# A change to a kernel

A Trainium2 kernel in raw Bass. Each change is traced through the code before it is run; then its result is given, and at the end why.

## The inputs

From the reference program:

~~~python
kernel_name = 'mk_seq_postln_d1_jaxref_r4_0c1eed'
~~~

The reference program's inputs, by name, type and shape:

~~~text
L0_attn_x: float32 [2, 2048, 256]
L0_attn_Wd: float32 [256, 256]
L0_attn_bd: float32 [256]
L0_attn_Wi: float32 [256, 256]
L0_attn_bi: float32 [256]
L0_attn_gamma: float32 [256]
L0_attn_beta: float32 [256]
L0_ffn_Wg: float32 [8, 256]
L0_ffn_routing_bias: float32 [8]
L0_ffn_W1: float32 [8, 682, 256]
L0_ffn_W2: float32 [8, 682, 256]
L0_ffn_W3: float32 [8, 256, 682]
L0_ffn_Ws1: float32 [682, 256]
L0_ffn_Ws2: float32 [682, 256]
L0_ffn_Ws3: float32 [256, 682]
~~~

## The kernel

This version passes the check below. Parts that the changes do not touch are left out, as marked.

~~~python
from contextlib import ExitStack
import numpy as np
import concourse.bass as bass
from concourse import mybir
P = 128
ALU = mybir.AluOpType
ACT = mybir.ActivationFunctionType
F32 = mybir.dt.float32
F16 = mybir.dt.float16
U32 = mybir.dt.uint32
AX_X = mybir.AxisListType.X
I32 = mybir.dt.int32
# ... lines 13 to 15 left out
TB = 256
JB = TB // P
# ... lines 18 to 33 left out
def build(nc, xT, x_tok, small, wpack, out):
# ... lines 35 to 40 left out
    FC, REM, KD = dims(H, D)
    NC = FC + 1
# ... lines 43 to 46 left out
    NS = N // TB
# ... lines 48 to 53 left out
    DW = NC * D
    HVS = 4
    SLOTS = 3
# ... lines 57 to 79 left out
    assert HVS == 4 and NC == 6
# ... lines 81 to 89 left out
    with ctx:
        def sb(name, shape, dt):
            return ctx.enter_context(nc.sbuf_tensor(name, shape, dt))
        def sem(name):
            return ctx.enter_context(nc.semaphore(name))
# ... lines 95 to 162 left out
        xb = ([sb(f"xb{n}", [P, 2 * KD, TB], F16) for n in range(2)]
              + [sb(f"xb_odd{n}", [P, 2 * KD, TB], F16) for n in range(2)]
              + [sb(f"xb_tail{n}", [P, 2 * KD, TL], F16) for n in range(2)])
        sil = sb("sil", [P, SLOTS, TL], F32)
        g32 = sb("g32", [P, SLOTS, TL], F32)
        g_hi = sb("g_hi", [P, NC, TL], F16)
# ... lines 169 to 181 left out
        psC = ctx.enter_context(nc.psum_tensor("psC", [P, 2, 512], F32))
# ... lines 183 to 193 left out
        pool_steps = sem("pool_steps")
        convert_steps = sem("convert_steps")
        products_ready = sem("products_ready")
        products_read = sem("products_read")
        table_loaded = sem("table_loaded")
        dve_steps = sem("dve_steps")
        u_filled = [sem(f"u_filled{b}") for b in range(B)]
        residual_ready = sem("residual_ready")
        half_beta_ready = sem("half_beta_ready")
        shared_high_ready = sem("shared_high_ready")
        shared_low_ready = sem("shared_low_ready")
        states_ready = sem("states_ready")
        states_turned = sem("states_turned")
        states_read = sem("states_read")
        moments1_ready = sem("moments1_ready")
        moments2_ready = sem("moments2_ready")
        rstd1_ready = sem("rstd1_ready")
        rstd2_ready = sem("rstd2_ready")
        first_normed = sem("first_normed")
        y_ready = sem("y_ready")
        y_high_ready = sem("y_high_ready")
        y_low_ready = sem("y_low_ready")
        sums_ready = sem("sums_ready")
        centring_steps = sem("centring_steps")
        turned_weights_ready = sem("turned_weights_ready")
        beta_summed = sem("beta_summed")
        beta_part_ready = sem("beta_part_ready")
        parts_summed = sem("parts_summed")
        parts_copied = sem("parts_copied")
        parts_turned = sem("parts_turned")
        parts_ready = sem("parts_ready")
        gate_steps = sem("gate_steps")
        logits_ready = sem("logits_ready")
        shifted_ready = sem("shifted_ready")
        exps_ready = sem("exps_ready")
        early_steps = sem("early_steps")
        route_steps = sem("route_steps")
        mask_ready = sem("mask_ready")
        ranks_ready = sem("ranks_ready")
        blocks_ready = sem("blocks_ready")
        places_ready = sem("places_ready")
        pad_places_ready = sem("pad_places_ready")
        payload_ready = sem("payload_ready")
        scattered = [[sem(f"scattered{k}_{i}") for i in range(FLIGHT if k == 0 else 2)] for k in range(K)]
        pads_written = [sem(f"pads_written{e}") for e in range(E)]
        weight_set_ready = sem("weight_set_ready")
        first_high_ready = sem("first_high_ready")
        first_low_ready = sem("first_low_ready")
        rows_marked = sem("rows_marked")
        sets_free = sem("sets_free")
        xb_loaded = sem("xb_loaded")
        row_weights_loaded = sem("row_weights_loaded")
        spare_filled = sem("spare_filled")
        up_ready = sem("up_ready")
        silu_ready = sem("silu_ready")
        gated_ready = sem("gated_ready")
        gated_high_ready = sem("gated_high_ready")
        high_doubled = sem("high_doubled")
        gated_low_ready = sem("gated_low_ready")
        down_ready = sem("down_ready")
        down_read = sem("down_read")
        rows_stored = sem("rows_stored")
        rows_gathered = [sem(f"rows_gathered{q}") for q in range(GS)]
        lot_ready = sem("lot_ready")
        norm_steps = sem("norm_steps")
        groups_normed = sem("groups_normed")
        last_normed = sem("last_normed")
        pool_moments_ready = sem("pool_moments_ready")
        pool_lot_steps = sem("pool_lot_steps")
        pool_lot_ready = sem("pool_lot_ready")
        out_stored = sem("out_stored")
        def two_groups(rows):
            return rows.rearrange("p j d -> p d j")
        def pair_stats(stats, q):
            return stats[:, JB * q:JB * (q + 1), :].rearrange("p j c -> p (j c)")
        def chunk_bank(c, T):
            return c % HVS if T <= TB else 2 * (c % 2)
        def second_product(c, T):
            bank = chunk_bank(c, T)
            return psA[:, bank, TB:TB + T] if T <= TB else psA[:, bank + 1, 0:T]
# ... lines 274 to 281 stand in the diff
        beta = sm[:, OB:OB + D]
        rb = sm[:, OR:OR + E]
        bd = sm[:, OC:OC + 2]
        bi = sm[:, OC + 2:OC + 4]
        wg = sm[:, OGW:OGW + KD * E]
        gamma_cols = sm[:, OGC:OGC + KD]
        beta_cols = sm[:, OGC + KD:OGC + 2 * KD]
        HALF = 2 * KD * P
        wdi = sm[:, OW:SM].rearrange("p (m w k e) -> p m w k e", m=KD, w=2, k=KD)
        NCONST = 15
        WARM = 10
        steps = range(NSTEP)
        MP = MW // 4
        pieces = [(a * MP, MP) for a in range(4)] + [(MW, DW // 2), (MW + DW // 2, DW // 2)]
        UP_PIECES = 4
        def parts_of(w, a, m):
            return [(wa[w][:, i, a:a + m] if a < MW else w3[w][:, i, a - MW:a - MW + m]) for i in range(2)]
        def whole(a, m):
            return m if a + m < MW + DW else m - D
        LOW_ORDER = [*range(0, NSTEP, B), *range(1, NSTEP, B)]
        def low_rank(s):
            return LOW_ORDER.index(s) + 1
        def step_of(n):
            return B * (n % (NT // B) // JT) + n // (NT // B)
        def tok(s):
            return (s % B) * (N // B) + s // B * TT
        def counted(eng, sem_, value):
            eng.wait_ge(sem_, value)
            eng.sem_inc(passed, 1)
        def one_row(ap, t):
            return ap[:, bass.ds(t, 1), :].rearrange("p a d -> p (a d)")
        def one(ap, t):
            return ap[:, bass.ds(t, 1), :].rearrange("p a d -> p (a d)")
        moves_rows = (nc.sync, nc.scalar)
        def expert_row(eng, e):
            word = eng.value_load(blocks[0:1, bass.ds(e, 1)], min_val=1, max_val=(NG + 1) * FIELD ** 2 - 1)
            groups = eng.snap(word & (FIELD - 1), min_val=1, max_val=NT)
            first = eng.snap((word >> FIELD_BITS) & (FIELD - 1), min_val=0, max_val=NR)
            group = eng.snap(word >> (2 * FIELD_BITS), min_val=0, max_val=NG) if eng in moves_rows else None
            return eng.snap(groups >> 1), eng.snap(groups & 1), first, group
        def pair_rows(eng, p):
            if eng in moves_rows:
                return [expert_row(eng, 2 * p + w) for w in range(2)]
            word = eng.value_load(pairs[0:1, bass.ds(p, 1)], min_val=1, max_val=(NT + 1) * FIELD ** 2 - 1)
            first = eng.snap(word & (FIELD - 1), min_val=0, max_val=NR)
            n = [eng.snap((word >> FIELD_BITS) & (FIELD - 1), min_val=1, max_val=NT),
                 eng.snap(word >> (2 * FIELD_BITS), min_val=1, max_val=NT)]
            return [(eng.snap(n[0] >> 1), eng.snap(n[0] & 1), first, None),
                    (eng.snap(n[1] >> 1), eng.snap(n[1] & 1), eng.snap(first + ((n[0] + 1) >> 1)), None)]
        def early_slot(i):
            return 4 + (SA - i) % 2
        def late_slot(i):
            return (i - S1) % 2
        def expert_blocks(eng, w, row, run):
            full, odd, first, group = row
            turns = eng.snap((full + 1) >> 1)
            def rows_from(n):
                return None if group is None else group + JB * n
            with eng.If(full > 0):
                with eng.Fori(0, turns) as i:
                    run(TB, first + 2 * i, rows_from(2 * i), 2 * w)
                    left = eng.snap(full - 2 * i)
                    with eng.If(left > 1):
                        run(TB, first + (2 * i + 1), rows_from(2 * i + 1), 2 * w + 1)
            with eng.If(odd > 0):
                run(TL, eng.snap(first + full), None if group is None else eng.snap(group + JB * full), 4 + w)
        def blocks_until(eng, e):
            full, odd, first, _ = expert_row(eng, e)
            return eng.snap(eng.snap(first + full) + odd)
        FINISH = [[S1 + q for q in OWN[i]] + list(range(sum(EXTRA[:i]), sum(EXTRA[:i + 1]))) for i in range(S2)]
        LOTS = [i for i in range(S2) if FINISH[i]]
        POOL_LOT = len(LOTS) - 2
        ORDER = []
        for i in range(S2):
            ORDER += [q for q in dict.fromkeys([S1 + i] + FINISH[i]) if q not in ORDER]
        assert sorted(ORDER) == list(range(NS))
        def experts(eng, run, first=None):
            with eng.Fori(0, E // 2) as p:
                pair = pair_rows(eng, p)
                for w in range(2):
                    if first:
# ... lines 363 to 365 left out
        def _(sp):
# ... lines 367 to 376 left out
            def room_for(b):
                if not isinstance(b, int):
                    counted(sp, xb_loaded, LOADS * b)
                    counted(sp, up_ready, NC * (b - 1))
# ... lines 381 to 383 left out
                if b > 1:
                    sp.wait_ge(up_ready, NC * (b - 1))
# ... lines 386 to 453 left out
        def _(pool):
# ... lines 455 to 478 left out
            pool.sem_inc(gated_low_ready, SLOTS)
# ... lines 480 to 694 left out
        def _(act):
# ... lines 696 to 721 left out
            def copy_sums(s):
# ... lines 723 to 725 left out
                act.activation(part_rows[:, :], psC[:, 0, P * (s % B):P * (s % B + 1)], ACT.Identity,
                               bias=beta_part[:, 0:1]).then_inc(parts_copied, 1)
            def copy_parts(s):
# ... lines 729 to 731 left out
                act.activation(parts[:, s % B, :, :],
                               psC[:, 1, P * (s % B):P * (s % B + 1)]
# ... lines 734 to 740 left out
            def chunk_steps(g, T):
                def silu(c):
                    act.wait_ge(up_ready, NC * g + c + 1)
                    act.wait_ge(gated_ready, NC * g + c + 1 - SLOTS + HVS)
                    n = P if c < FC else R2
                    r0 = 0 if c < FC else R2
                    act.activation(sil[r0:r0 + n, c % SLOTS, 0:T], psA[0:n, chunk_bank(c, T), 0:T], ACT.Silu,
                                   scale=1.0 / (XS * WS)).then_inc(silu_ready, 1)
                def high(c):
                    act.wait_ge(gated_ready, NC * g + c + 1 + HVS)
                    n = P if c < FC else R2
                    act.activation(g_hi[0:n, c, 0:T], gated_rows(g, c, 0, n, T), ACT.Copy).then_inc(gated_high_ready, 1)
                    if c == FC:
                        act.wait_ge(gated_high_ready, NC * g + c + 1)
# ... lines 755 to 760 left out
            act.activation(beta_part[:, 0:1], psC[:, 1, 3 * P:3 * P + 1], ACT.Copy).then_inc(beta_part_ready, 1)
# ... lines 762 to 789 left out
            def ffn_block(g, T=TB, beside=None):
                silu, high = chunk_steps(g, T)
                silu(0)
                for c in range(1, NC):
# ... lines 794 to 797 left out
                high(NC - 1)
# ... lines 799 to 854 left out
            def store(lot):
# ... lines 856 to 860 left out
                for run in [[q for q in pairs if q >= S1], [q for q in pairs if q < S1]]:
                    if run:
                        q, m = run[0], len(run)
                        act.dma_start(out[q * TB:(q + m) * TB, :].rearrange("(j p) d -> p j d", p=P),
# ... lines 865 to 879 left out
        def _(pe):
# ... lines 881 to 918 left out
            def weight_sums(n):
                if n:
                    pe.wait_ge(centring_steps, KD + 1)
                for k in range(KD):
                    rhs = centred[:, k * E:(k + 1) * E] if n else wg[:, k * E:(k + 1) * E]
                    last = pe.matmul(psC[:, 1, 2 * P + n * E:2 * P + (n + 1) * E], ones32[:, :], rhs,
                                     start=(k == 0), stop=(k == KD - 1))
                last.then_inc(sums_ready, 1)
            def beta_sum():
                pe.wait_ge(turned_weights_ready, 1)
                for k in range(KD):
                    for j in range(JT):
                        last = pe.matmul(psC[Q * j:Q * (j + 1), 1, 3 * P:3 * P + 1], turned_weights[:, 0, k, :],
                                         half_beta_cols[:, k:k + 1], start=(k == 0), stop=(k == KD - 1))
                last.then_inc(beta_summed, 1)
            def gate_sums(s):
# ... lines 935 to 937 left out
                for n, src in enumerate((xt[s % XT], st[b])):
                    for k in range(KD):
                        for j in range(JT):
                            last = pe.matmul(psC[Q * j:Q * (j + 1), 0, P * b:P * (b + 1)],
# ... lines 942 to 944 left out
            def turn_parts(s):
# ... lines 946 to 948 left out
                pe.transpose(psC[:, 1, P * (s % B):P * (s % B + 1)], part_rows[:, :], ident[:, :])\
                    .then_inc(parts_turned, 1)
            def ranks():
                pe.wait_ge(mask_ready, 1)
                m = mask_h[:, :, :].rearrange("p t e -> p (t e)")
                pe.matmul(psC[:, 1, 0:NT * E], tri[:, :], m, start=True, stop=True)
                pe.matmul(psC[:, 1, NT * E:2 * NT * E], ones[:, :], m, start=True, stop=True).then_inc(ranks_ready, 1)
            def up(w, g, chunks, T=TB, slot=0, beside=None):
# ... lines 957 to 964 left out
                for c in chunks:
                    if T <= TB:
                        before = c - 4 if c >= 4 else (c + 4 if c + 4 < NC else c) - NC
                    else:
                        before = c - 2 if c >= 2 else (-1 if c == 0 else TAIL_BANK - NC)
                    pe.wait_ge(gated_ready, NC * g + before + 1 + HVS)
                    if c == (TAIL_BANK if T <= TB else TAIL_BANK // 2):
# ... lines 972 to 978 left out
            def down(w, g, T=TB):
                W3 = w3[w][:, :, :].rearrange("p s (c d) -> p s c d", d=D)
                for c in range(NC):
                    pe.wait_ge(gated_low_ready, NC * g + c + 1 + SLOTS)
# ... lines 983 to 993 left out
            def ffn_block(w, g, T=TB, slot=0, between=None, beside=None):
                up(w, g, range(NC), T, slot, beside)
# ... lines 996 to 1032 left out
            def expert_turns(w, beside):
                with pe.If_lt(first_of[w][pe.engine], past_of[w][pe.engine]):
                    first = pe.snap(first_of[w], donate=True, min_val=SA, max_val=SA + NR)
                    past = pe.snap(past_of[w], donate=True, min_val=SA, max_val=SA + NR)
                    with pe.Fori(first, past, 2) as g:
                        ffn_block(w, g, TB, 2 * w, beside=beside)
                        odd = pe.snap(g + 1)
                        with pe.If(odd < past):
                            ffn_block(w, odd, TB, 2 * w + 1, beside=beside)
# ... lines 1042 to 1045 left out
            for _ in range(WARM - 1):
                pe.matmul(psC[:, 0, :], ones[:, :], zeros[:, 0:D].bitcast(F16), start=True, stop=True)
# ... lines 1048 to 1089 left out
            assert E // 2 <= NC
# ... lines 1091 to 1106 left out
        def _(dve):
# ... lines 1108 to 1175 left out
            def shared_low(i):
# ... lines 1177 to 1182 left out
                if full < m:
                    dve.wait_ge(shared_low_ready, i + 1)
                    for r, end in MIXED:
                        dve.tensor_copy(lo[r:end, full:m], hi[r:end, full:m]).then_inc(shared_low_ready, 1)
            def centre_first():
                dve.wait_ge(sums_ready, 1)
                for k in range(KD):
                    c.add(dve.scalar_tensor_tensor(turned_weights[:, 0, k, 0:E], psC[:, 1, 2 * P:2 * P + E], -1.0 / D,
# ... lines 1191 to 1196 left out
            def centre_second():
# ... lines 1198 to 1200 left out
                for k in range(KD):
                    ins = dve.scalar_tensor_tensor(turned_weights[:, 1, k, E:2 * E], psC[:, 1, 2 * P + E:2 * P + 2 * E],
# ... lines 1203 to 1242 left out
            def count():
                dve.wait_ge(mask_ready, 1)
                dve.wait_ge(ranks_ready, 1)
                t.add(dve.tensor_copy(tot[:, :, :], psC[:, 1, NT * E:2 * NT * E].rearrange("p (t e) -> p e t", e=E)))
                t.wait()
                t.add(dve.tensor_tensor_scan(inc[:, :, :].rearrange(flat), seg[:, :, :].rearrange(flat),
                                             tot[:, :, :].rearrange(flat), 0.0, ALU.mult, ALU.add))
                t.wait()
                t.add(dve.tensor_scalar(cnt_i[:, 0, :], inc[:, :, NT - 1], 1.0, P - 1.0, ALU.mult, ALU.add))
                t.wait()
                t.add(dve.tensor_single_scalar(cnt_i[:, 1, :], cnt_i[:, 0, :], P.bit_length() - 1,
                                               ALU.logical_shift_right))
                t.wait()
                t.add(dve.tensor_scalar(ngroup, cnt_i[:, 1, :], float(JB), None, ALU.max))
                t.wait()
                t.add(dve.tensor_tensor_scan(upto, one8[:, :], ngroup, 0.0, ALU.mult, ALU.add))
                t.wait()
                t.add(dve.tensor_tensor(start, upto, ngroup, ALU.subtract))
                t.add(dve.tensor_tensor(inc[:, :, :], tot[:, :, :], inc[:, :, :], ALU.subtract))
                t.wait()
            def block_counts():
                t.add(dve.tensor_copy(cnt_i[:, 2, :], ngroup))
                t.wait()
                t.add(dve.tensor_single_scalar(cnt_i[:, 1, :], cnt_i[:, 2, :], 1, ALU.logical_shift_right))
                t.wait()
                t.add(dve.tensor_copy(nblock, cnt_i[:, 1, :]))
                t.wait()
                t.add(dve.scalar_tensor_tensor(turns, nblock, 2.0 * JB, ngroup, ALU.mult, ALU.subtract))
                t.add(dve.tensor_tensor_scan(b_upto, one8[:, :], nblock, 0.0, ALU.mult, ALU.add))
                t.wait()
                t.add(dve.tensor_tensor(b_upto, b_upto, nblock, ALU.subtract))
            def block_words():
                t.wait()
                both = turns.rearrange("p (q w) -> p q w", w=2)
                t.add(dve.scalar_tensor_tensor(pair_n[:, :], both[:, :, 1], float(FIELD), both[:, :, 0],
                                               ALU.mult, ALU.add))
                t.add(dve.scalar_tensor_tensor(nblock, start, float(FIELD), b_upto, ALU.mult, ALU.add))
                t.wait()
                t.add(dve.scalar_tensor_tensor(pairs[:, :], pair_n[:, :], float(FIELD),
                                               b_upto.rearrange("p (q w) -> p q w", w=2)[:, :, 0],
                                               ALU.mult, ALU.add))
                t.wait()
                dve.scalar_tensor_tensor(blocks[:, :], nblock, float(FIELD), turns, ALU.mult, ALU.add)\
                    .then_inc(blocks_ready, 1)
            def place_keys():
                t.add(dve.scalar_tensor_tensor(inc[:, :, :], start.unsqueeze(2).to_broadcast([P, E, NT]), -float(P),
                                               inc[:, :, :], ALU.mult, ALU.add))
                t.wait()
                t.add(dve.tensor_tensor(key[:, :, :], inc[:, :, :].rearrange("p e t -> p t e"),
                                        psC[:, 1, 0:NT * E].rearrange("p (t e) -> p t e", e=E), ALU.subtract))
                t.wait()
                t.add(dve.scalar_tensor_tensor(key[:, :, :], key[:, :, :], BIG, mask_h[:, :, :], ALU.add, ALU.mult))
                t.wait()
            def largest_keys(lo, hi):
                for n in range(lo, hi):
                    ins = dve.max(top[:, n, :], key[:, n, :])
                t.add(ins)
            def places():
                t.wait()
                dve.tensor_scalar(place[:, :, :], top[:, :, 0:K].rearrange("p t k -> p k t"), -1.0, BIG,
                                  ALU.mult, ALU.add).then_inc(places_ready, 1)
            def pads():
                t.add(dve.scalar_tensor_tensor(tail, start, float(P), cnt_i[:, 0, :], ALU.mult, ALU.add))
                t.add(dve.tensor_scalar(limit, upto, float(P), None, ALU.mult))
                t.wait()
                t.add(dve.scalar_tensor_tensor(pad[:, :, :], tail.unsqueeze(2).to_broadcast([P, E, JB]), 1.0 - P,
                                               iota_r[:, :].unsqueeze(1).to_broadcast([P, E, JB]), ALU.add, ALU.add))
                t.wait()
                t.add(dve.tensor_tensor(past_limit[:, :, :], pad[:, :, :],
                                        limit.unsqueeze(2).to_broadcast([P, E, JB]), ALU.is_ge))
                t.wait()
                dve.scalar_tensor_tensor(pad_at[:, :, :], past_limit[:, :, :], BIG, pad[:, :, :], ALU.mult, ALU.add)\
                    .then_inc(pad_places_ready, 1)
            def first_low(i):
                a, m = pieces[i]
                hi, lo = parts_of(0, a, m)
                dve.wait_ge(first_high_ready, i + 1)
                if i == 0:
                    dve.wait_ge(sets_free, 1)
                full = whole(a, m)
                dve.scalar_tensor_tensor(lo, stage[:, a:a + m], WS, hi, ALU.mult, ALU.subtract)\
                    .then_inc(first_low_ready, 1)
                if full < m:
                    dve.wait_ge(first_low_ready, i + 1)
                    for r, end in MIXED:
# ... lines 1328 to 1334 stand in the diff
                    dve.scalar_tensor_tensor(gated_rows(g, c, 0, n, T), src, 1.0 / (XS * WS),
                                             sil[r0:r0 + n, c % SLOTS, 0:T], ALU.mult, ALU.mult).then_inc(gated_ready, 1)
                def low(c):
                    dve.wait_ge(gated_high_ready, NC * g + c + 1)
                    if c < FC:
                        rows = [(g_lo[:, c, 0:T], 0, P)]
                    else:
                        rows = [(g_hi[R2:R2 + Q, c, 0:T], 0, Q), (g_hi[Q:REM, c, 0:T], Q, REM)]
                    for dst, r, end in rows:
                        last = dve.tensor_tensor(dst, gated_rows(g, c, r, end, T), g_hi[r:end, c, 0:T], ALU.subtract)
                    last.then_inc(gated_low_ready, 1)
                return gated, low
            def ffn_block(g, T=TB, beside=None):
                gated, low = chunk_steps(g, T)
                for c in range(NC):
                    gated(c)
                    if beside:
                        beside(c)
                    if c:
                        low(c - 1)
                low(NC - 1)
                if beside:
                    beside(NC)
            gated_first, low_first = chunk_steps(0, TL)
            def add_shared(g, tiles):
                dve.wait_ge(down_ready, g + 1)
                for j, n in enumerate(tiles):
                    ins = dve.scalar_tensor_tensor(one(y, n), down_sum(j), 1.0 / WS, one(y, n), ALU.mult, ALU.add)
                ins.then_inc(down_read, 1)
            t = Tally(dve, dve_steps)
            dve.wait_ge(wdi_loaded[0], 16)
            centre_first()
            centre_second()
            dve.wait_ge(consts_ready, NCONST)
            for s, m in ((0, 0), (0, 1), (1, 0)):
                scan(s, m)
            dve.wait_ge(small_loaded, 16)
            for s in steps:
                first_norm(s)
                if s - 1 in (0, 2):
                    low_rows(s - 1)
                if s + 2 < NSTEP:
                    scan(s + 2, 0)
                if 1 <= s <= len(pieces):
                    shared_low(s - 1)
                if s == EARLY:
                    gated_first(0)
                    gated_first(1)
            early = Tally(dve, early_steps)
            late = Tally(dve, route_steps)
            t = early
            def routed_beside(g):
                def step(c):
                    if g == 1 and c == 0:
                        largest_late()
                        choose(EARLY_CHOSEN, MID_CHOSEN)
                    elif g == 1 and c == 1:
                        choose(MID_CHOSEN, NT)
                        mark_chosen()
                    elif g == 1 and c in (2, 3):
                        low_half(4, c - 2)
                        if c == 3:
                            shift()
                    elif g == 1 and c == 4:
                        count()
                    elif g == 1 and c == NC:
                        place_keys()
                    elif g == 2 and c < 2:
                        largest_keys(c * NT // 2, (c + 1) * NT // 2)
                        if c == 1:
                            places()
                    elif g == 2 and c == 2:
                        weigh()
                    elif g == 2 and c == 4:
                        block_counts()
                    elif g == 2 and c == NC:
                        first_low(0)
                    elif g == 3 and c < 2:
                        low_half(6, c)
                    elif g == 3 and c < 4:
# ... lines 1415 to 1417 left out
                    elif g == 3 and c == NC:
# ... lines 1419 to 1428 left out
                    elif g == 5 and c == NC:
# ... lines 1430 to 1513 left out
def pack(a):
    x = np.asarray(a["L0_attn_x"])
    B, T, D = x.shape
# ... lines 1517 to 1533 left out
    FC, REM, KD = dims(H, D)
# ... lines 1535 to 1561 left out
~~~

## The check

Each version is built for the chip and then run in the instruction-level simulator with its race detector on. The run must end, and the outputs must be finite and agree with the reference within bounds. A version can fail by a data race, a semaphore race, a deadlock, NaN or inf, wrong values, a read of memory that it has not written, or a refusal by the build. The simulator fills memory that was never written with NaN and refuses most reads of bytes that still belong to an earlier tile.

## Change 1, to the kernel above

~~~diff
--- before.py
+++ after.py
@@ -274,8 +274,10 @@
         def down_sum(j):
             return psB[:, j, 0:D] if j < JB else psA[:, TAIL_BANK, 0:D]
         def gated_rows(g, c, r, end, T):
-            if isinstance(g, int) and g < 2 or c % SLOTS == 0:
+            if isinstance(g, int) and g < 2 or c % SLOTS == 0 and T > TB:
                 return g32[r:end, c % SLOTS, 0:T]
+            if c % SLOTS == 0:
+                return psC[r:end, 0, TB:TB + T]
             return psC[r:end, c % SLOTS - 1, 0:T]
         block = ctx.enter_context(nc.Block())
         gamma = sm[:, OG:OG + D]
@@ -1328,7 +1330,7 @@
                         dve.tensor_copy(lo[r:end, full:m], hi[r:end, full:m]).then_inc(first_low_ready, 1)
             def chunk_steps(g, T):
                 def gated(c):
-                    dve.wait_ge(gated_low_ready, NC * g + c + 1)
+                    dve.wait_ge(gated_low_ready, NC * g + c + 1 + (1 if c == 0 and T <= TB else 0))
                     dve.wait_ge(silu_ready, NC * g + c + 1)
                     r0, n = (0, P) if c < FC else (R2, R2)
                     src = second_product(c, T) if c < FC else psA[R2:P, chunk_bank(c, T), 0:T]
~~~

### Trace

1. Diff by hunk.
 - Hunk 1, `gated_rows`: for `g` not a Python int below 2, `c % SLOTS == 0` (c = 0 and 3) and `T <= TB`, the rows move from SBUF `g32[..., 0, 0:T]` to `psC[r:end, 0, TB:TB + T]`. T > TB and g of 0 or 1 keep g32.
 - Hunk 2, `gated(c)`: for c = 0 with T <= TB, the `gated_low_ready` threshold rises by one.

2. Layout. psC is `[P, 2, 512]` F32, so each index of dim 1 is one 2 KiB bank; columns 256 to 511 fit and T = 256 stays in bounds. With SLOTS = 3 and NC = 6, the chunks of a 256-wide block now go: c = 0 bank 0 upper half, c = 1 bank 0 lower half, c = 2 bank 1, c = 3 bank 0 upper, c = 4 bank 0 lower, c = 5 bank 1. Before, c = 0 and 3 were in SBUF, so consecutive chunks never shared a PSUM bank.

3. Operand legality. `gated` writes fp32 from one PSUM input (`second_product`) and SBUF `sil`; `low` reads one PSUM input and SBUF g_hi; `high` is a ScalarE read of PSUM. VectorE may take at most one PSUM tensor input, and both instructions keep to that. Only c < FC is affected (c = 0, 3, FC = 5), so the split rows of the last chunk do not move. Legal.

4. Can the raised wait hang? `gated_low_ready` starts at SLOTS = 3 from `pool.sem_inc(gated_low_ready, SLOTS)`. For c = 0 of a 256-wide block g the threshold is NC * g + 0 + 1 + 1, meaning NC * g - 1 completed lows, global chunks 0 to NC * g - 2. The last of them is c = 4 of block g - 1. The VectorE order in `ffn_block` has `low(4)` and `low(5)` issued before the next block's `gated(0)`, so the count reaches NC * g + 3. No deadlock, and the threshold stays below what arrives.

5. Across blocks: does the new c = 0 write meet a reader of bank 0 from the block before? The last readers are ScalarE's `high(3)` and `high(4)`; VectorE's own `low(3)` and `low(4)` are among the lows that the threshold of step 4 waits for. `low(4)` waits `gated_high_ready >= NC * g + 5`, on the same queue ahead of the next `gated(0)`. Both ScalarE reads have ended by then. Older users of bank 0 (gate sums, `copy_sums`) precede routing, and chunk 1 of block 2 already wrote that bank in the passing version. This boundary is ordered.

6. Within a 256-wide block with g >= 2, first trip. VectorE runs gated(0), gated(1), low(0), gated(2), low(1), and so on, from `gated(c)` followed by `if c: low(c - 1)`. gated(1) waits `gated_low_ready >= NC * g + 1 + 1` (lows up to c = 4 of block g - 1, already in) and `silu_ready >= NC * g + 2`. In a 256-wide block it then writes psC bank 0, columns 0 to 255. ScalarE's `high(0)` waits `gated_ready >= NC * g + 0 + 1 + HVS` and reads bank 0, columns 256 to 511, all 128 partitions. Does anything put high(0) before gated(1)? The only wait that names high(0)'s completion is low(0)'s `gated_high_ready >= NC * g + 1`, and low(0) is issued after gated(1).

7. Could `silu_ready` close it? That needs ScalarE to run high(0) before silu(1). Lines 794 to 797 of its loop are left out. VectorE's loop suggests the other way: it lets `gated(c)` go one ahead of `low(c - 1)`. With silu(1) ahead of high(0), gated(1) and high(0) become ready at about the same time.

8. Middle trips. gated(3) follows low(1) on the queue, so high(1) in bank 0 has ended; gated(2) is in bank 1 against high(1) in bank 0, and is clear. gated(4) (bank 0) follows low(2) and waits lows up to chunk 1; high(3) reads bank 0 with only low(3) waiting for it, and low(3) is issued after gated(4). So the pattern of step 6 repeats at c = 4. Last trip: gated(5) is in bank 1 against high(4) in bank 0, and is clear.

9. Is a disjoint half of a bank safe? The Trainium skill (PSUM page) states that ScalarE and VectorE on one bank and the same 32-partition quadrants collide even at disjoint columns. The hardware does not arbitrate. The added wait covers only c = 0.

10. Weighing: legality, bounds, the count and the block boundary close. The pairs high(0) with gated(1), and high(3) with gated(4), share bank 0 with no printed ordering. The forecast is a PSUM bank conflict, reported as a data race, in the first 256-wide block with g >= 2; the remaining doubt is ScalarE's hidden loop order.

Verdict before the run: it fails with a data race (chance of passing: 22 in 100).

### Result

The version failed with a data race.

~~~text
PsumBankConflict: PSUM bank conflict (core 0): DVE WRITE(psC) and the earlier Activation READ(psC) both use PSUM bank 6, partitions 0-31, and nothing orders them: the earlier instruction is Activation instruction #186 and engine DVE is only synchronized with Activation instructions through #185.
Prior Instruction I-4453 : ACT Activation wait:S[gated_ready]>=R[Activation_tmp_4450] out=[dt.float16@g_hi_set:[[2304, 128], [1, 256]]] in=[dt.float32@psC_set+256:[[1024, 128], [1, 256]], 0, 1, 0] func=ActivationFunctionType.Copy  update:S[gated_high_ready]++1
Current Instruction I-11320 : DVE TensorScalarPtr wait:S[silu_ready]>=R[DVE_tmp_11311] out=[dt.float32@psC_set:[[1024, 128], [1, 256]]] in=[dt.float32@psA_set+768:[[2048, 128], [1, 256]], 0.0009765625, dt.float32@sil_set+384:[[1152, 128], [1, 256]]] op0=AluOpType.mult reverse0=False op1=AluOpType.mult reverse1=False apply_transpose=False is_tensor_scalar_addr=False is_scalar_tensor_tensor=True is_tensor_tensor_scan=False negate_second_output=False  update:S[gated_ready]++1
~~~

## Trying a fix

Step 6 found this: the Activation READ at `psC_set+256` is `high(0)`, #186, and the DVE WRITE at `psC_set` is `gated(1)`, ordered only through #185. Step 8 missed that `low(0)` and `high(1)` also share bank 0 unordered, so neighbouring chunks need different banks.

~~~diff
--- before.py
+++ after.py
@@ -277,6 +277,7 @@
             if isinstance(g, int) and g < 2 or c % SLOTS == 0 and T > TB:
                 return g32[r:end, c % SLOTS, 0:T]
-            if c % SLOTS == 0:
-                return psC[r:end, 0, TB:TB + T]
+            if T <= TB:
+                half = TB * (c // 2 % 2)
+                return psC[r:end, c % 2, half:half + T]
             return psC[r:end, c % SLOTS - 1, 0:T]
         block = ctx.enter_context(nc.Block())
@@ -1331,5 +1332,5 @@
             def chunk_steps(g, T):
                 def gated(c):
-                    dve.wait_ge(gated_low_ready, NC * g + c + 1 + (1 if c == 0 and T <= TB else 0))
+                    dve.wait_ge(gated_low_ready, NC * g + c + 1 + (1 if T <= TB else 0))
                     dve.wait_ge(silu_ready, NC * g + c + 1)
                     r0, n = (0, P) if c < FC else (R2, R2)
~~~

Banks alternate by chunk, across the block boundary too, so `gated(c + 1)` and `low(c - 1)` avoid the bank of `high(c)`. The raised wait makes `low(c - 2)` finish before `gated(c)`, and that low already waited for `high(c - 2)`. It was issued earlier on the same queue, so the count cannot hang. Half-bank reuse comes later still, and wide blocks keep their layout. The left-out loop order of ScalarE is the remaining risk. Chance of passing: 88 in 100.

The patched version passed the check.

The run confirms the patched version in the simulator; it was not run on a chip. The alternating banks cure the fault and keep chunks 0 and 3 in PSUM for 256-wide blocks. No run tested the wider wait alone, and it gives up starting `gated(c)` before `low(c - 2)` has completed. "Half-bank reuse comes later still" is false across blocks: chunks 4 and 5 hand their halves to the next 256-wide block's 0 and 1, two chunks later. The raised wait orders that handover: there `gated(0)` waits for `low(4)` and `gated(1)` for `low(5)` of the block before. "Neighbouring chunks need different banks" is stricter than the rule: a wait that orders the two engines' accesses in a shared bank would also meet it, and was not tried.

## Why change 1 failed

The rule is in the message and on the PSUM page of the Trainium skill: two engines that use one bank and quadrant at the same time collide even at disjoint columns. In the passing kernel chunks 0 and 3 lay in SBUF `g32`, so `high(0)` and `gated(1)` shared no bank and needed no order between them. Overlap on a chip would raise `PSUM_COLLISION` and could corrupt the read (not run).

The trace in hindsight. The forecast was right. Steps 6 and 9 decided it, and both hold for the 256-wide blocks.

Step 7 rested on left-out ScalarE lines; the message settles the doubt, since no order reached `gated(1)` from the read. Step 10's "first 256-wide block with g >= 2" stays unsettled: the ScalarE wait in the message is on a register, so the block it reports is loop-driven, not the literal g = 2, and the widths of the earlier blocks are not printed.

The second pair, `high(3)` with `gated(4)`, is likely a race too but was not reported. Nor were the paired reads, `low(0)` with `high(1)` and `low(3)` with `high(4)`, which step 10 leaves out. The patched version puts each of these pairs in two different banks.

To carry over. When a ring of buffers is moved into PSUM, list the bank and quadrants of each chunk, not only its columns. Wherever chunks that can be in flight together share a bank and a quadrant, check that the two engines' accesses are ordered one way or the other: here the write of chunk c+1 against the other engine's read of chunk c, and reads against reads as well.
